# A change to a kernel

A Trainium2 kernel in raw Bass. Each change is traced through the code before it is run; then its result is given, and at the end why.

## The inputs

From the reference program:

~~~python
kernel_name = 'mk_sandwich_d1_jaxref_r4_2c6490'
~~~

The reference program's inputs, by name, type and shape:

~~~text
L0_attn_hidden_states: float32 [2, 2048, 512]
L0_attn_Wq: float32 [2048, 512]
L0_attn_bq: float32 [2048]
L0_attn_Wk: float32 [512, 512]
L0_attn_bk: float32 [512]
L0_attn_Wv: float32 [512, 512]
L0_attn_bv: float32 [512]
L0_attn_Wo: float32 [512, 2048]
L0_ffn_wg: float32 [32, 512]
L0_ffn_w1: float32 [32, 512, 192]
L0_ffn_v1: float32 [32, 512, 192]
L0_ffn_w2: float32 [32, 192, 512]
~~~

## The kernel

This version passes the check below. Parts that the changes do not touch are left out, as marked.

~~~python
import concourse.bass as bass
from concourse import mybir
from contextlib import ExitStack
BATCH, SEQ, HID = 2, 2048, 512
HEADS, KV_HEADS, HEAD_DIM = 16, 4, 128
EXPERTS, TOP_K, FFN = 32, 8, 192
P = 128
TOKENS = BATCH * SEQ
TILES = TOKENS // P
BATCH_TILES = SEQ // P
KC = HID // P
GROUP = HEADS // KV_HEADS
CHUNKS = HEADS // GROUP
ATTN_EPS, NORM_EPS = 1e-6, 1e-5
W_COL, ID_COL, ROW = HID, HID + EXPERTS, HID + EXPERTS + 4
PAIR = 2 * P
SPARE = 2 * P
PAGE = 2 * P
TRASH = TOKENS
UP = 2 * FFN
W13 = KC * UP
W2H, W2L, W2X = 2 * W13, 2 * W13 + HID, 2 * W13 + 2 * HID
WSET = 2 * W13 + 3 * HID
WSETS = 4
PAGES = TOKENS * TOP_K // P + EXPERTS
EXTRA = PAGES
MAX_TILES = PAGES + 2
RING = 4
RAW_N = W13 + 2 * HID
FSTEPS = TOKENS // PAIR
PIECES = [(k * UP, UP) for k in range(KC)] + [(W13, HID), (W13 + HID, HID)]
FRING = 8
XRING = 14
FOUT = 4
def layer(nc, x_in, wkv_in, bq_in, bkv_in, wq_in, wo_in, wg_in, w13_in, w2_in, out):
    f32, f32r, i32, u32 = mybir.dt.float32, mybir.dt.float32r, mybir.dt.int32, mybir.dt.uint32
    ALU, ACT, AX = mybir.AluOpType, mybir.ActivationFunctionType, mybir.AxisListType
    sorted_dram = nc.dram_tensor("sorted_rows", ((PAGES + 1) * PAGE, ROW), f32, kind="Internal").ap()
    pages_dram = nc.dram_tensor("page_list", (TILES, EXPERTS, 2), f32, kind="Internal").ap()
    acc_dram = nc.dram_tensor("moe_sum", (TOKENS + SPARE, HID), f32, kind="Internal").ap()
    x2_dram = nc.dram_tensor("after_attention", (TOKENS, HID), f32, kind="Internal").ap()
    ctx = ExitStack()
    with ctx:
        def sb(name, shape, dt=f32):
            return ctx.enter_context(nc.sbuf_tensor(name, shape, dt))
        def sem(name):
            return ctx.enter_context(nc.semaphore(name))
        def wait(eng, s, v):
            if not (isinstance(v, int) and v <= 0):
                eng.wait_ge(s, v)
        def stand(eng):
            eng.sem_inc(s_stood, 1)
        WB = sb("WB", [P, 2 * KC * HEADS * HEAD_DIM + 2 * HEADS * HID], f32r)
        NQ, NM = KC * HEADS * HEAD_DIM, HEADS * HID
# ... lines 55 to 60 left out
        XHF, XLF, SHF, SLF = [sb(name, [P, 2 * HID], f32r) for name in ("XH", "XL", "SH", "SL")]
        XH, XL, SH, SL = [t[:, :].rearrange("p (i k n) -> p i k n", i=2, k=KC) for t in (XHF, XLF, SHF, SLF)]
        RAW = sb("RAW", [P, RAW_N])
        raw2 = [RAW[:, 1024 * i:1024 * (i + 1)] for i in range(2)]
        XF = sb("X", [P, 2 * HID])
        X = XF[:, :].rearrange("p (i n) -> p i n", i=2)
        XN = sb("XN", [P, HID])
        LATE = sb("LATE", [P, RAW_N])
        XRES = LATE[:, 0:2 * HID].rearrange("p (i n) -> p i n", i=2)
        row = LATE[:, 2 * HID:4 * HID].rearrange("p (i n) -> p i n", i=2)
        ksum1 = LATE[:, 4 * HID:5 * HID]
        BIG = sb("BIG", [P, 4112])
# ... lines 73 to 82 left out
        XR, SG, HX, TAIL = 0, 2 * ROW, 2 * ROW + 2 * FFN, ROW - W_COL
        WR = HX + 4 * P
        xr = BIG[:, XR:SG].rearrange("p (i n) -> p i n", i=2)
        hx = BIG[:, HX:WR].rearrange("p (i n) -> p i n", i=2)
        PADROW = WR + RING * TAIL
        padrow = BIG[:, PADROW:PADROW + 2 * ROW].rearrange("p (b n) -> p b n", b=2)
        COMPARE, COMPARES = PADROW + 2 * ROW, 3
        same = [BIG[:, COMPARE + i * MAX_TILES:COMPARE + (i + 1) * MAX_TILES] for i in range(COMPARES)]
        yb = X
        bq = sb("bq", [P, HEADS * HEAD_DIM])
# ... lines 93 to 111 left out
        mhalf = sb("mhalf", [P, 1])
# ... lines 113 to 130 left out
        AT, ES = MAX_TILES + 2, 4 * EXPERTS
        tn = bq[:, 0:ES].rearrange("p (i n) -> p i n", i=4)
        step = bq[:, ES:ES + 2 * EXPERTS].rearrange("p (i n) -> p i n", i=2)
        table = bq[0:1, 2 * ES:2 * ES + 3 * EXPERTS].bitcast(i32).rearrange("p (i n) -> p i n", i=3)
        pair_n = bq[0:1, 3 * ES:3 * ES + 1].bitcast(i32)
        listed = bq[:, 3 * ES + 2:3 * ES + 2 + 2 * TILES // 4].rearrange("p (k j) -> p k j", j=2)
        at_listed = bq[:, 3 * ES + 32:3 * ES + 32 + TILES // 4]
        fours = bq[:, 3 * ES + 64:3 * ES + 64 + EXPERTS]
        iota_g = bq[:, 4 * ES:4 * ES + MAX_TILES]
        at_tile = bq[0:1, 7 * ES:7 * ES + 3 * AT].bitcast(i32).rearrange("p (i n) -> p i n", i=3)
# ... lines 141 to 160 left out
        PS = ctx.enter_context(nc.psum_tensor("bank", [P, 8 * HID], f32))
        bank = [PS[:, i * HID:(i + 1) * HID] for i in range(8)]
# ... lines 163 to 165 left out
        ET, EU, EH, ED = 0, 2 * HID, 4 * HID, 6 * HID
        raws = [RAW, LATE]
# ... lines 168 to 171 left out
        s_whi, s_wlo = sem("weights_high"), sem("weights_low")
# ... lines 173 to 197 left out
        s_pst, s_pld = sem("page_list_stored"), sem("page_list_loaded")
        s_pcmp, s_pmm, s_notep = sem("page_compare"), sem("page_sums"), sem("page_step")
        s_col, s_cmp, s_tmm, s_tiles = sem("expert_columns"), sem("tile_compare"), sem("tile_sums"), sem("tile_table_ready")
        s_ewr, s_ehi, s_elo = [sem("ew_loaded0"), sem("ew_loaded1")], sem("ew_high"), sem("ew_low")
        s_pad0 = sem("padding_ready")
        s_fill, s_fillx = [sem("pads_filled0"), sem("pads_filled1")], sem("spare_page_filled")
        s_ld = [sem("rows_loaded0"), sem("rows_loaded1")]
        s_wr, s_T, s_exh, s_exl = sem("row_tails"), sem("e_transposed"), sem("e_high"), sem("e_low")
# ... lines 206 to 214 left out
        def pairs_of(lo, hi, eng, body):
            with eng.Fori(lo // 2, hi // 2) as p:
                body(2 * p, 0)
                body(2 * p + 1, 1)
        A_PLAN = [(0, 2), (2, 16), (16, 18), (18, 32)]
        B_PLAN = [(0, 6), (6, 16), (16, 20), (20, 30), (30, 36)]
        def run_a(eng, body):
            for lo, hi in A_PLAN:
                if hi - lo > 6:
                    pairs_of(lo, hi, eng, body)
                else:
                    for u in range(lo, hi):
                        body(u, u % 2)
        def run_b(eng, body):
            for lo, hi in B_PLAN:
                if hi - lo > 7:
                    pairs_of(lo, hi, eng, lambda t, s, b=lo // BATCH_TILES: body(t, s, b))
                else:
                    for t in range(lo, hi):
                        body(t, t % 2, min(t // BATCH_TILES, 1))
        def live(t, lag=0):
            return not isinstance(t, int) or 0 <= t - lag < TILES
        def each_expert(eng, body):
            eng.wait_ge(s_tabd, 1)
            def one(e, q):
                n = eng.value_load(table[0:1, 0, bass.ds(e, 1)], min_val=1, max_val=TOKENS // P + 1)
                first = eng.value_load(table[0:1, 1, bass.ds(e, 1)], min_val=0, max_val=MAX_TILES)
                body(e, q, first, n)
                return first + n
            with eng.Fori(0, EXPERTS // WSETS - 1) as r:
                for q in range(WSETS):
                    one(r * WSETS + q, q)
            for e in range(EXPERTS - WSETS, EXPERTS):
                total = one(e, e % WSETS)
            return total
        def at(base, parity, size, n):
            return bass.ds(parity * size + base, n)
        def load_weights(eng, e, i):
            to = raws[i]
            eng.dma_start(to[:, 0:W13], w13_in[bass.ds(e, 1), :, :].rearrange("a p n -> p (a n)")).then_inc(s_ewr[i], 16)
            eng.dma_start(to[:, W13:W13 + HID], w2_in[bass.ds(e, 1), 0:P, :].rearrange("a p n -> p (a n)")).then_inc(s_ewr[i], 16)
            eng.dma_start(to[:, W13 + HID:RAW_N], w2_in[bass.ds(e, 1), P:FFN, :].to_broadcast((2, FFN - P, HID))).then_inc(s_ewr[i], 16)
        def moe_sp(sp):
            def fill_pads(e, i):
                row = sp.value_load(table[0:1, 2, bass.ds(e, 1)], min_val=0, max_val=PAGES * PAGE)
                sp.dma_start(sorted_dram[bass.ds(row, P), :], padrow[:, 0, :]).then_inc(s_fill[i], 16)
            def load_rows(g, s):
                row = sp.value_load(at_tile[0:1, 2, bass.ds(g + 2, 1)], min_val=0, max_val=PAGES * PAGE)
                sp.wait_ge(s_T, g + 1)
                sp.wait_ge(s_wr, g + 1)
                stand(sp)
                sp.dma_start(xr[:, s, :], sorted_dram[bass.ds(row, P), :]).then_inc(s_ld[s], 16)
            def load_x2(f, r):
                sp.dma_start(fx[:, bass.ds(r, 1), :, :].rearrange("p a j n -> p (a j) n"),
                             x2_dram[bass.ds(f * PAIR, PAIR), :].rearrange("(j p) n -> p j n", p=P)).then_inc(s_fx, 16)
# ... lines 270 to 290 left out
            def pair(p, fill=False):
                for s in range(2):
                    g = 2 * p + s
                    if fill:
                        sp.wait_ge(s_fill[s], 16 * p + 16)
                        stand(sp)
                    load_rows(g, s)
                    if fill:
                        fill_pads(g + 2, s)
# ... lines 300 to 306 left out
            total = sp.value_load(pair_n[0:1, 0:1], min_val=TOKENS * TOP_K // P // 2, max_val=PAGES // 2)
            with sp.Fori(EXPERTS // 2 - 1, total) as p:
                pair(p)
            load_rows(2 * total, 0)
            pairs = sp.value_load(pair_n[0:1, 0:1], min_val=TOKENS * TOP_K // P // 2, max_val=PAGES // 2)
            for i in range(2):
                sp.wait_ge(s_add[i], 16 * pairs + 16)
                stand(sp)
            def load(f, r):
                sp.dma_start(fa[:, r, :, :], acc_dram[bass.ds(f * PAIR, PAIR), :].rearrange("(j p) n -> p j n", p=P)).then_inc(s_fl[r], 16)
            def store(f, r):
                sp.wait_ge(s_fo, f + 1)
                sp.dma_start(out[bass.ds(f * PAIR, PAIR), :].rearrange("(j p) n -> p j n", p=P), fn[:, r, :, :]).then_inc(s_fst[r], 16)
            for f in range(FRING):
                load(f, f)
# ... lines 322 to 329 left out
        def moe_pe(pe):
# ... lines 331 to 343 left out
            last.then_inc(s_tmm, 1)
            def rows_t(g, s, p):
                pe.wait_ge(s_ld[s], 16 * p + 16)
                pe.wait_ge(s_exl, g)
                for k in range(KC):
                    last = nc.tensor.transpose(et[s][:, k * P:(k + 1) * P], xr[:, s, k * P:(k + 1) * P], ident[:, :])
                last.then_inc(s_T, 1)
            def up(g, s, off):
                pe.wait_ge(s_exl, g + 2)
                pe.wait_ge(s_h, g + 1)
                for k in range(KC):
                    wh = WB[:, bass.ds(off + k * UP, UP)]
                    wl = WB[:, bass.ds(off + (W13 + k * UP), UP)]
                    nc.tensor.matmul(eu[s][:, 0:UP], XL[:, s, k, :], wh, start=k == 0, stop=False)
                    nc.tensor.matmul(eu[s][:, 0:UP], XH[:, s, k, :], wh, start=False, stop=False)
                    last = nc.tensor.matmul(eu[s][:, 0:UP], XH[:, s, k, :], wl, start=False, stop=k == KC - 1)
                last.then_inc(s_U, 1)
            def act_t(g, s):
                pe.wait_ge(s_h, g + 3)
                pe.wait_ge(s_hl, g + 2)
                for c in range(2):
                    last = nc.tensor.transpose(eh[s][:, c * P:(c + 1) * P], hx[:, s, c * P:(c + 1) * P], ident[:, :])
                last.then_inc(s_H, 1)
            def down(g, s, off):
                pe.wait_ge(s_hl, g + 4)
                pe.wait_ge(s_y, g + 3)
                w2h, w2l, w2x = [WB[:, bass.ds(off + o, HID)] for o in (W2H, W2L, W2X)]
                nc.tensor.matmul(ed[s], SL[:, s, 0, :], w2h, start=True, stop=False)
                nc.tensor.matmul(ed[s], SH[:, s, 0, :], w2h, start=False, stop=False)
                nc.tensor.matmul(ed[s], SH[:, s, 0, :], w2l, start=False, stop=False)
                nc.tensor.matmul(ed[s], SL[:, s, 1, :], w2x, start=False, stop=False)
                nc.tensor.matmul(ed[s], SH[:, s, 1, :], w2x, start=False, stop=True).then_inc(s_D, 1)
            def slot_at(i):
                return pe.value_load(at_tile[0:1, 0, bass.ds(i, 1)], min_val=0, max_val=(WSETS - 1) * WSET)
            pe.wait_ge(s_ld[0], 16)
            for k in range(KC):
                last = nc.tensor.transpose(et[0][:, k * P:(k + 1) * P], xr[:, 0, k * P:(k + 1) * P], ident[:, :])
            last.then_inc(s_T, 1)
            pe.wait_ge(s_tiles, 1)
            pairs = pe.value_load(pair_n[0:1, 0:1], min_val=TOKENS * TOP_K // P // 2, max_val=PAGES // 2)
            with pe.Fori(0, pairs) as p:
                for s in range(2):
                    g = 2 * p + s
                    before, now = slot_at(g), slot_at(g + 2)
                    rows_t(g + 1, 1 - s, p + s)
                    up(g, s, now)
                    act_t(g - 1, 1 - s)
                    down(g - 2, s, before)
            total = 2 * pairs
            act_t(total - 1, 1)
            down(total - 2, 0, slot_at(total))
            down(total - 1, 1, slot_at(total + 1))
        def moe_act(act):
            act.sem_inc(s_y, 2)
            def weights_high(e, q, i, piece):
                if piece == 0:
                    act.wait_ge(s_ewr[i], (e - i) * 24 + 48)
                src, n = PIECES[piece]
                to = q * WSET + (src if src < W13 else W2H if src == W13 else W2X)
                nc.scalar.activation(WB[:, to:to + n], raws[i][:, src:src + n], ACT.Copy).then_inc(s_ehi, 1)
            def rows_high(g, parity):
                act.wait_ge(s_T, g + 3)
                act.wait_ge(s_U, g)
                nc.scalar.activation(XHF[:, at(0, parity, HID, HID)], PS[:, at(ET, parity, HID, HID)], ACT.Copy).then_inc(s_exh, 1)
            def silu(g, parity):
                act.wait_ge(s_U, g + 2)
                act.wait_ge(s_h, g + 1)
                nc.scalar.activation(BIG[:, at(SG, parity, FFN, FFN)], PS[:, at(EU, parity, HID, FFN)], ACT.Silu).then_inc(s_sg, 1)
            def act_high(g, parity):
                act.wait_ge(s_H, g + 3)
                act.wait_ge(s_D, g + 2)
                nc.scalar.activation(SHF[:, at(0, parity, HID, 2 * P)], PS[:, at(EH, parity, HID, 2 * P)], ACT.Copy).then_inc(s_hh, 1)
            def evacuate(g, parity):
                act.wait_ge(s_D, g + 4)
                act.wait_ge(s_yf, g + 3)
                nc.scalar.activation(XF[:, at(0, parity, HID, HID)], PS[:, at(ED, parity, HID, HID)], ACT.Copy).then_inc(s_y, 1)
            act.wait_ge(s_ex, TILES)
            nc.scalar.activation(negmax[:, :], mhalf[:, :], ACT.Silu)
            act.wait_ge(s_q, 4 * TILES)
            for e in range(2):
                for piece in range(len(PIECES)):
                    weights_high(e, e, e, piece)
            act.wait_ge(s_elo, 1)
            load_weights(act, 2, 0)
            act.wait_ge(s_T, 3)
            nc.scalar.activation(XHF[:, 0:HID], PS[:, ET:ET + HID], ACT.Copy).then_inc(s_exh, 1)
            def body(e, q, first, n):
                def tile(g):
                    same = g & 1
                    other = (g + 1) & 1
                    rows_high(g + 1, other)
                    silu(g, same)
                    act_high(g - 1, other)
                    evacuate(g - 2, same)
                with act.Fori(0, n) as i:
                    tile(first + i)
                if not (isinstance(e, int) and e + 3 >= EXPERTS):
                    act.wait_ge(s_elo, e + 2)
                    stand(act)
                    load_weights(act, e + 3, (q + 1) % 2)
                if not (isinstance(e, int) and e + 2 >= EXPERTS):
                    for piece in range(len(PIECES)):
                        weights_high(e + 2, (q + 2) % WSETS, q % 2, piece)
            total = each_expert(act, body)
            act_high(total - 1, 1)
            evacuate(total - 2, 0)
            evacuate(total - 1, 1)
# ... lines 451 to 461 left out
        def moe_dve(dve):
            dve.wait_ge(s_rk, 2 * TILES)
            dve.wait_ge(s_posf, TILES)
            tab = [0]
            def done(inst):
                tab[0] += 1
                inst.then_inc(s_tab, 1)
            def settled():
                dve.wait_ge(s_tab, tab[0])
            dve.wait_ge(s_plist, 2 * TILES)
# ... lines 472 to 489 left out
            done(nc.vector.scalar_tensor_tensor(odd[:, 1:2], odd[:, 0:1], -2.0, total, ALU.mult, ALU.add))
            done(nc.vector.tensor_copy(step[:, 1, 1:EXPERTS], tn[:, 2, 0:EXPERTS - 1]))
            done(nc.vector.memset(step[:, 1, 0:1], 0.0))
            done(nc.vector.memset(step[:, 0, :], float(WSET)))
            settled()
            done(nc.vector.tensor_tensor(tn[:, 3, :], tn[:, 3, :], tn[:, 2, :], ALU.subtract))
            done(nc.vector.memset(step[:, 0, :].rearrange("p (r q) -> p r q", q=WSETS)[:, :, 0:1], float((1 - WSETS) * WSET)))
            done(nc.vector.tensor_tensor(odd[:, 2:3], odd[:, 0:1], odd[:, 1:2], ALU.add))
            settled()
            done(nc.vector.memset(step[:, 0, 0:1], 0.0))
            done(nc.vector.tensor_tensor(tn[:, 2, EXPERTS - 1:EXPERTS], tn[:, 2, EXPERTS - 1:EXPERTS], odd[:, 1:2], ALU.add))
            settled()
            nc.vector.tensor_copy(table[:, 0:2, :], tn[0:1, 2:4, :])
            nc.vector.tensor_copy(pair_n[:, :], odd[0:1, 2:3]).then_inc(s_tabd, 1)
            for i, (which, src) in enumerate(((ident[:, 0:EXPERTS], step[:, 0, :]), (ident[:, 0:EXPERTS], step[:, 1, :]), (fours, tn[:, 3, :]),
                                              (ident[:, 0:EXPERTS], iota_e[:, :]))):
# ... lines 506 to 519 left out
            dve.wait_ge(s_pmm, steps - COMPARES + 1)
            nc.vector.tensor_scalar(same[steps % COMPARES], iota_g[:, :], col[:, 2:3], None, ALU.is_equal).then_inc(s_pcmp, 1)
            dve.wait_ge(s_pcmp, steps + 1)
            nc.vector.tensor_scalar(iota_g[:, :], iota_g[:, :], col[:, 2:3], None, ALU.is_ge).then_inc(s_cmp, 1)
            dve.wait_ge(s_tmm, 1)
            nc.vector.memset(at_tile[:, :, 0:2], 0)
            for i in range(2):
                nc.vector.tensor_copy(at_tile[:, i, 2:2 + MAX_TILES], bank[6 + i][0:1, 0:MAX_TILES])
            dve.wait_ge(s_pmm, steps + 1)
            nc.vector.tensor_scalar(at_tile[:, 2, 2:2 + MAX_TILES], bank[5][0:1, 0:MAX_TILES], float(PAGE), None, ALU.mult).then_inc(s_tiles, 1)
            dve.wait_ge(s_o, 4 * TILES)
            nc.vector.memset(SH[:, 0, 0:2, :].bitcast(f32), 0.0)
# ... lines 532 to 536 left out
            dve.sem_inc(s_hl, 2)
            dve.sem_inc(s_wr, 2)
            dve.sem_inc(s_aid, 1)
            def weights_low(e, q, i, piece):
                dve.wait_ge(s_ehi, len(PIECES) * e + piece + 1)
                w = WB[:, q * WSET:(q + 1) * WSET]
                src, n = PIECES[piece]
                if src < W13:
                    low, high, rows = w[:, W13 + src:W13 + src + n], w[:, src:src + n], slice(0, P)
                elif src == W13:
                    low, high, rows = w[:, W2L:W2L + n], w[:, W2H:W2H + n], slice(0, P)
                else:
                    low, high, rows = w[64:P, W2X:W2X + n], w[64:P, W2X:W2X + n], slice(64, P)
                last = nc.vector.tensor_tensor(low, raws[i][rows, src:src + n], high.bitcast(f32), ALU.subtract)
                if piece + 1 == len(PIECES):
                    last.then_inc(s_elo, 1)
            def tail_at(g):
                return ((g + RING) & (RING - 1)) * TAIL
            def rows_low(g, parity):
                dve.wait_ge(s_T, g + 3)
                dve.wait_ge(s_aid, g)
                nc.vector.tensor_copy(BIG[:, bass.ds(tail_at(g) + WR, TAIL)], BIG[:, at(XR + W_COL, parity, ROW, TAIL)]).then_inc(s_wr, 1)
                dve.wait_ge(s_exh, g + 1)
                nc.vector.tensor_tensor(XLF[:, at(0, parity, HID, HID)], PS[:, at(ET, parity, HID, HID)],
                                        XHF[:, at(0, parity, HID, HID)].bitcast(f32), ALU.subtract).then_inc(s_exl, 1)
            def gate(g, parity, e):
                dve.wait_ge(s_sg, g + 1)
                dve.wait_ge(s_H, g + 1)
                dve.wait_ge(s_wr, g + 3)
                w = BIG[:, bass.ds(tail_at(g) + e + WR, 1)]
                nc.vector.scalar_tensor_tensor(BIG[:, at(HX, parity, 2 * P, P)], BIG[:, at(SG, parity, FFN, P)], w,
                                               PS[:, at(EU + FFN, parity, HID, P)], ALU.mult, ALU.mult)
                shape, twice = (P, 2, FFN - P), "p (a n) -> p a n"
                nc.vector.scalar_tensor_tensor(BIG[:, at(HX + P, parity, 2 * P, P)].rearrange(twice, a=2),
                                               BIG[:, at(SG + P, parity, FFN, FFN - P)].rearrange(twice, a=1).to_broadcast(shape), w,
                                               PS[:, at(EU + FFN + P, parity, HID, FFN - P)].rearrange(twice, a=1).to_broadcast(shape),
                                               ALU.mult, ALU.mult).then_inc(s_h, 1)
            def act_low(g, parity):
                dve.wait_ge(s_hh, g + 2)
                nc.vector.tensor_tensor(SLF[:, at(0, parity, HID, 2 * P)], PS[:, at(EH, parity, HID, 2 * P)],
                                        SHF[:, at(0, parity, HID, 2 * P)].bitcast(f32), ALU.subtract).then_inc(s_hl, 1)
            def add_index(g, parity):
                dve.wait_ge(s_yf, g + 3)
                nc.vector.tensor_copy(aidx[:, at(0, parity, 1, 1)], BIG[:, bass.ds(tail_at(g) + (WR + ID_COL - W_COL), 1)]).then_inc(s_aid, 1)
            for e in range(2):
                for piece in range(len(PIECES)):
                    weights_low(e, e, e, piece)
            dve.wait_ge(s_T, 3)
            nc.vector.tensor_copy(BIG[:, WR:WR + TAIL], BIG[:, XR + W_COL:XR + ROW]).then_inc(s_wr, 1)
            dve.wait_ge(s_exh, 1)
            nc.vector.tensor_tensor(XLF[:, 0:HID], PS[:, ET:ET + HID], XHF[:, 0:HID].bitcast(f32), ALU.subtract).then_inc(s_exl, 1)
            def body(e, q, first, n):
                def tile(g):
                    same = g & 1
                    other = (g + 1) & 1
                    rows_low(g + 1, other)
                    gate(g, same, e)
                    act_low(g - 1, other)
                    add_index(g - 2, same)
                with dve.Fori(0, n) as i:
                    tile(first + i)
                if not (isinstance(e, int) and e + 2 >= EXPERTS):
                    for piece in range(len(PIECES)):
                        weights_low(e + 2, (q + 2) % WSETS, q % 2, piece)
            total = each_expert(dve, body)
            act_low(total - 1, 1)
            add_index(total - 2, 0)
            add_index(total - 1, 1)
            def stats(f, r):
                dve.wait_ge(s_fl[r], (f - r) * (16 // FRING) + 16)
                for j in range(2):
                    nc.vector.bn_stats(fbs[:, r, j, :], fa[:, r, j, :]).then_inc(s_fbs, 1)
            def aggregate(f, r):
                dve.wait_ge(s_fbs, 2 * f + 2)
                stand(dve)
                for j in range(2):
                    nc.vector.bn_aggr(fmv[:, r, j, :], fbs[:, r, j, :]).then_inc(s_fmv, 1)
            def shift(f, r):
                dve.wait_ge(s_frs, f + 1)
                nc.vector.scalar_tensor_tensor(fnm[:, r, :], fmv[:, r, :, 0], -1.0, frs[:, r, :], ALU.mult, ALU.mult).then_inc(s_fnm, 1)
            def add(f):
                dve.wait_ge(s_fn, f + 1)
                if f % XRING == 0:
                    dve.wait_ge(s_fx, 16 * min(f + XRING, FSTEPS))
                nc.vector.tensor_tensor(fn[:, f % FOUT, :, :], fx[:, f % XRING, :, :], fn[:, f % FOUT, :, :], ALU.add).then_inc(s_fo, 1)
# ... lines 622 to 662 left out
            def load_x(u, s, t):
                wait(sp, s_xn, u - 1)
                sp.dma_start(X[:, s, :], x_in[bass.ds(t * P, P), :]).then_inc(s_x[s], 16)
# ... lines 666 to 703 left out
            def load_wo(b):
                for c in range(HEADS // 2):
                    if b == 0 and c < 2:
                        sp.wait_ge(s_wlo, KC + 15 + c)
                    else:
                        sp.wait_ge(s_m, HEADS * b + 2 * c - 2)
                    sp.dma_start(raw2[c % 2].rearrange("p (a n) -> p a n", a=2),
                                 wo_in[2 * c:2 * c + 2, :, :].rearrange("a p n -> p a n")).then_inc(s_raw[c % 2], 16)
# ... lines 712 to 740 left out
            def split_matmuls(ps, terms, start=True, stop=True, inc=None):
                for i, (w, m) in enumerate(terms):
                    last = nc.tensor.matmul(ps, w, m, start=start and i == 0, stop=stop and i == len(terms) - 1)
                return last
            def three(wh, wl, mh, ml):
                return [(wl, mh), (wh, ml), (wh, mh)]
            def t_x(u, s, du=1):
                pe.wait_ge(s_xn, u + 1)
                wait(pe, s_xl, u)
                if isinstance(u, int) and u in (TILES + 2, TILES + BATCH_TILES + 2):
                    pe.wait_ge(s_ktc, 1 + (u - TILES) // BATCH_TILES)
                for k in range(KC):
                    last = nc.tensor.transpose(pt[:, k * P:(k + 1) * P], XN[:, k * P:(k + 1) * P], ident[:, :])
                last.then_inc(s_xt, 1)
# ... lines 755 to 767 left out
            def kv_clear(b):
                wait(pe, s_kvev, b)
                for i in range(2):
                    nc.tensor.matmul(pkv[i][:, :], zero[:, 0:P], zero, start=True, stop=False, skip_group_check=True)
            def kv_add(u, s, stop=False):
                pe.wait_ge(s_sk, u + 1)
                pe.wait_ge(s_vx, u + 1)
                n = HEAD_DIM + 1
                for h in range(KV_HEADS):
                    last = nc.tensor.matmul(pkv[h // 2][:, (h % 2) * 256:(h % 2) * 256 + n], sk[:, s, h * P:(h + 1) * P],
                                            vx[:, s, h, 0:n], start=False, stop=stop, skip_group_check=True)
                last.then_inc(s_acc, 1)
            def a_body(u, s):
                kv_tile(u, s)
                if isinstance(u, int) and u == 0:
                    return
                if isinstance(u, int) and u in (1, 17):
                    kv_clear(u // 16)
                kv_add(u - 1, 1 - s, stop=isinstance(u, int) and u == 16)
# ... lines 787 to 872 left out
            def x_high(u, s, free, at_least):
                act.wait_ge(s_xt, u + 1)
                wait(act, free, at_least)
                nc.scalar.activation(XH[:, s, :, :].rearrange("p k n -> p (k n)"), pt[:, :], ACT.Copy).then_inc(s_xh, 1)
            def x_norm(u, s):
                act.wait_ge(s_rs, u + 1)
                wait(act, s_xt, u)
                nc.scalar.activation(XN[:, :], X[:, s, :], ACT.Identity, bias=nmr[:, 0:1], scale=rs[:, 0:1]).then_inc(s_xn, 1)
            def w_high(dst, src, sem_loaded, value):
                act.wait_ge(sem_loaded, value)
                nc.scalar.activation(dst, src, ACT.Copy).then_inc(s_whi, 1)
# ... lines 884 to 904 left out
            def kv_out(b):
                act.wait_ge(s_acc, BATCH_TILES * (b + 1))
                for i in range(2):
                    last = nc.scalar.activation(kvs[b][:, 2 * i:2 * i + 2, :],
                                                pkv[i][:, :].rearrange("p (h n) -> p h n", h=2)[:, :, 0:HEAD_DIM + 1], ACT.Copy)
                last.then_inc(s_kvev, 1)
# ... lines 911 to 921 left out
            def fold(b):
                act.wait_ge(s_kt, b + 1)
                nc.scalar.activation(kvt[:, :, :].rearrange("p h n -> p (h n)"), pt[:, :], ACT.Copy).then_inc(s_ktc, 1)
                for h in range(HEADS):
                    act.wait_ge(s_m, HEADS * b + h + 1)
                    nc.scalar.activation(m_hi[:, h * HID:(h + 1) * HID], pq[h % 2][:, :], ACT.Copy).then_inc(s_mhi, 1)
# ... lines 928 to 991 left out
            def mean_var(src, slot, s_stats, s_out, n, s_used):
                wait(dve, s_used, n - 1)
                nc.vector.bn_stats(bst[:, slot, :], src).then_inc(s_stats, 1)
                dve.wait_ge(s_stats, n)
                stand(dve)
                nc.vector.bn_aggr(mv[:, slot, :], bst[:, slot, :]).then_inc(s_out, 1)
            def x_stats(u, s, loads):
                dve.wait_ge(s_x[s], 16 * loads)
                mean_var(X[:, s, :], 0, s_bs, s_mv, u + 1, s_rs)
            def x_low(u, s):
                dve.wait_ge(s_xh, u + 1)
                hi = XH[:, s, :, :].rearrange("p k n -> p (k n)")
                nc.vector.tensor_tensor(XL[:, s, :, :].rearrange("p k n -> p (k n)"), pt[:, :], hi.bitcast(f32),
                                        ALU.subtract).then_inc(s_xl, 1)
            def w_low(lo, hi, src, n):
                dve.wait_ge(s_whi, n)
                nc.vector.tensor_tensor(lo, src, hi.bitcast(f32), ALU.subtract).then_inc(s_wlo, 1)
# ... lines 1009 to 1052 left out
            def fold(b):
                for h in range(HEADS):
                    dve.wait_ge(s_mhi, HEADS * b + h + 1)
                    cols = slice(h * HID, (h + 1) * HID)
                    nc.vector.tensor_tensor(m_lo[:, cols], pq[h % 2][:, :], m_hi[:, cols].bitcast(f32), ALU.subtract).then_inc(s_mlo, 1)
            def norm_rec(j, i, b, c):
                dve.wait_ge(s_sq, j + 1)
                for h in range(GROUP):
                    cols = slice(h * P, (h + 1) * P)
                    nc.vector.tensor_tensor_reduce(prod[:, cols], e[:, i, cols], ksumb[b][:, c * P:(c + 1) * P], 1.0, ATTN_EPS,
                                                   ALU.mult, ALU.add, nrm[:, h:h + 1]).then_inc(s_red, 1)
                dve.wait_ge(s_red, GROUP * j + GROUP)
                nc.vector.reciprocal(rec[:, i, :], nrm[:, :]).then_inc(s_rec, 1)
# ... lines 1066 to 1087 left out
            def ranks(t):
                dve.wait_ge(s_rank, t + 1)
                wait(dve, s_pf, t)
                wait(dve, s_used, t)
                nc.vector.scalar_tensor_tensor(rank[:, :], pr[:, 64:64 + EXPERTS], 1.0 / PAGE, used[:, :], ALU.mult, ALU.add).then_inc(s_rk, 1)
                wait(dve, s_need, t)
                nc.vector.scalar_tensor_tensor(carry[:, :], pr[:, 128:128 + EXPERTS], 1.0 / PAGE, used[:, :], ALU.mult, ALU.add).then_inc(s_rk, 1)
# ... lines 1095 to 1126 left out
            def last_pages(t):
                dve.wait_ge(s_notep, t + 1)
                dve.wait_ge(s_spot, 3 * t + 2)
                nc.vector.scalar_tensor_tensor(page0[:, :], plist[:, :, 1], 0.5, page0[:, :], ALU.add, ALU.max).then_inc(s_pages, 1)
            def list_places(t, s):
                wait(dve, s_id, 2 * t)
                nc.vector.tensor_copy(srow[:, s, ID_COL:ID_COL + 1], idf[:, :]).then_inc(s_id, 1)
                dve.wait_ge(s_id, 2 * t + 1)
                nc.vector.tensor_scalar(idf[:, :], idf[:, :], float(P), None, ALU.add).then_inc(s_id, 1)
                dve.wait_ge(s_posf, t + 1)
                nc.vector.tensor_scalar(pos[:, s, :], posf[:, :], float(PAGE), None, ALU.mult).then_inc(s_pos, 1)
# ... lines 1138 to 1187 left out
            def add_rows(s, rows):
                nc.gpsimd.indirect_dma_start(acc_dram[:, :], bass.IndirectOffsetOnAxis(aidx[:, s:s + 1], 0), rows, None,
                                             compute_op=ALU.add).then_inc(s_add[s], 16)
# ... lines 1191 to 1219 left out
            def pages_needed(t):
                pool.wait_ge(s_rk, 2 * t + 2)
                wait(pool, s_used, t)
                wait(pool, s_plist, 2 * t)
                wait(pool, s_notep, t)
                stand(pool)
                nc.gpsimd.tensor_scalar(need[:, :], carry[:, :], 0.0, None, ALU.is_gt).then_inc(s_need, 1)
            def note_pages(t, s):
                pool.wait_ge(s_page, t + 1)
                wait(pool, s_pst, 16 * t)
                wait(pool, s_pages, t)
                nc.gpsimd.tensor_tensor(pages[:, :], pages[:, :], need[:, :], ALU.add).then_inc(s_plist, 1)
                nc.gpsimd.tensor_tensor(plist[:, :, 1], page[:, s, :], need[:, :], ALU.mult).then_inc(s_notep, 1)
                pool.wait_ge(s_plist, 2 * t + 1)
                pool.wait_ge(s_notep, t + 1)
                nc.gpsimd.tensor_tensor(plist[:, :, 0], pages[:, :], need[:, :], ALU.mult).then_inc(s_plist, 1)
# ... lines 1236 to 1274 left out
def kernel(**inputs):
# ... lines 1276 to 1294 left out
    args = [nc.dram_tensor(k, v.shape, mybir.dt.from_np(v.dtype), kind="ExternalInput").ap() for k, v in arrays.items()]
    out = nc.dram_tensor("out", (TOKENS, HID), mybir.dt.float32, kind="ExternalOutput").ap()
    x, wkv, bq, bkv, wq, wo, wg, w13, w2 = args
# ... lines 1298 to 1301 left out
~~~

## The check

Each version is built for the chip and then run in the instruction-level simulator with its race detector on. The run must end, and the outputs must be finite and agree with the reference within bounds. A version can fail by a data race, a semaphore race, a deadlock, NaN or inf, wrong values, a read of memory that it has not written, or a refusal by the build. The simulator fills memory that was never written with NaN and refuses most reads of bytes that still belong to an earlier tile.

## Change 1, to the kernel above

~~~diff
--- before.py
+++ after.py
@@ -19,16 +19,19 @@
 TRASH = TOKENS
 UP = 2 * FFN
 W13 = KC * UP
-W2H, W2L, W2X = 2 * W13, 2 * W13 + HID, 2 * W13 + 2 * HID
-WSET = 2 * W13 + 3 * HID
+W2H, W2X = W13, W13 + HID
+RAW_N = W13 + 2 * HID
+LOW = RAW_N
+W2L = LOW + W13
+WSET = LOW + W13 + HID
+PIECE = HID
+LOW_PIECES, HIGH_PIECES = 4, 5
 WSETS = 4
 PAGES = TOKENS * TOP_K // P + EXPERTS
 EXTRA = PAGES
 MAX_TILES = PAGES + 2
 RING = 4
-RAW_N = W13 + 2 * HID
 FSTEPS = TOKENS // PAIR
-PIECES = [(k * UP, UP) for k in range(KC)] + [(W13, HID), (W13 + HID, HID)]
 FRING = 8
 XRING = 14
 FOUT = 4
@@ -131,7 +134,9 @@
         AT, ES = MAX_TILES + 2, 4 * EXPERTS
         tn = bq[:, 0:ES].rearrange("p (i n) -> p i n", i=4)
         step = bq[:, ES:ES + 2 * EXPERTS].rearrange("p (i n) -> p i n", i=2)
-        table = bq[0:1, 2 * ES:2 * ES + 3 * EXPERTS].bitcast(i32).rearrange("p (i n) -> p i n", i=3)
+        marks = XN[:, 0:EXPERTS]
+        table = bq[0:1, 2 * ES:2 * ES + 4 * EXPERTS].bitcast(i32).rearrange("p (i n) -> p i n", i=4)
+        words = bq[0:1, 7 * ES - 2 * EXPERTS:7 * ES].rearrange("p (i n) -> p i n", i=2)
         pair_n = bq[0:1, 3 * ES:3 * ES + 1].bitcast(i32)
         listed = bq[:, 3 * ES + 2:3 * ES + 2 + 2 * TILES // 4].rearrange("p (k j) -> p k j", j=2)
         at_listed = bq[:, 3 * ES + 32:3 * ES + 32 + TILES // 4]
@@ -198,7 +203,8 @@
         s_pst, s_pld = sem("page_list_stored"), sem("page_list_loaded")
         s_pcmp, s_pmm, s_notep = sem("page_compare"), sem("page_sums"), sem("page_step")
         s_col, s_cmp, s_tmm, s_tiles = sem("expert_columns"), sem("tile_compare"), sem("tile_sums"), sem("tile_table_ready")
-        s_ewr, s_ehi, s_elo = [sem("ew_loaded0"), sem("ew_loaded1")], sem("ew_high"), sem("ew_low")
+        s_ewr = [sem("ew_loaded0"), sem("ew_loaded1")]
+        s_eh, s_ehx, s_elo = sem("ew_high_piece"), sem("ew_high_all"), sem("ew_low_all")
         s_pad0 = sem("padding_ready")
         s_fill, s_fillx = [sem("pads_filled0"), sem("pads_filled1")], sem("spare_page_filled")
         s_ld = [sem("rows_loaded0"), sem("rows_loaded1")]
@@ -234,12 +240,13 @@
                         body(t, t % 2, min(t // BATCH_TILES, 1))
         def live(t, lag=0):
             return not isinstance(t, int) or 0 <= t - lag < TILES
-        def each_expert(eng, body):
+        def each_expert(eng, row, ready, body):
             eng.wait_ge(s_tabd, 1)
             def one(e, q):
-                n = eng.value_load(table[0:1, 0, bass.ds(e, 1)], min_val=1, max_val=TOKENS // P + 1)
-                first = eng.value_load(table[0:1, 1, bass.ds(e, 1)], min_val=0, max_val=MAX_TILES)
-                body(e, q, first, n)
+                word = eng.value_load(table[0:1, row, bass.ds(e, 1)], min_val=512 + 32768, max_val=8 * 32768 - 1)
+                first, n, m = word & 511, (word >> 9) & 63, word >> 15
+                ready(e, q)
+                body(e, q, first, n, m)
                 return first + n
             with eng.Fori(0, EXPERTS // WSETS - 1) as r:
                 for q in range(WSETS):
@@ -251,9 +258,11 @@
             return bass.ds(parity * size + base, n)
         def load_weights(eng, e, i):
             to = raws[i]
-            eng.dma_start(to[:, 0:W13], w13_in[bass.ds(e, 1), :, :].rearrange("a p n -> p (a n)")).then_inc(s_ewr[i], 16)
-            eng.dma_start(to[:, W13:W13 + HID], w2_in[bass.ds(e, 1), 0:P, :].rearrange("a p n -> p (a n)")).then_inc(s_ewr[i], 16)
-            eng.dma_start(to[:, W13 + HID:RAW_N], w2_in[bass.ds(e, 1), P:FFN, :].to_broadcast((2, FFN - P, HID))).then_inc(s_ewr[i], 16)
+            for part, src in ((to[:, 0:W13], w13_in[bass.ds(e, 1), :, :]), (to[:, W13:W13 + HID], w2_in[bass.ds(e, 1), 0:P, :]),
+                              (to[0:FFN - P, W13 + HID:RAW_N], w2_in[bass.ds(e, 1), P:FFN, :])):
+                eng.dma_start(part, src.rearrange("a p n -> p (a n)")).then_inc(s_ewr[i], 16)
+        def converts(e):
+            return not isinstance(e, int) or e + 2 < EXPERTS
         def moe_sp(sp):
             def fill_pads(e, i):
                 row = sp.value_load(table[0:1, 2, bass.ds(e, 1)], min_val=0, max_val=PAGES * PAGE)
@@ -307,7 +316,8 @@
             total = sp.value_load(pair_n[0:1, 0:1], min_val=TOKENS * TOP_K // P // 2, max_val=PAGES // 2)
             with sp.Fori(EXPERTS // 2 - 1, total) as p:
                 pair(p)
-            load_rows(2 * total, 0)
+            for s in range(2):
+                load_rows(2 * total + s, s)
             pairs = sp.value_load(pair_n[0:1, 0:1], min_val=TOKENS * TOP_K // P // 2, max_val=PAGES // 2)
             for i in range(2):
                 sp.wait_ge(s_add[i], 16 * pairs + 16)
@@ -348,12 +358,14 @@
                 for k in range(KC):
                     last = nc.tensor.transpose(et[s][:, k * P:(k + 1) * P], xr[:, s, k * P:(k + 1) * P], ident[:, :])
                 last.then_inc(s_T, 1)
-            def up(g, s, off):
+            def up(g, s, e, off):
+                pe.wait_ge(s_elo, e + 1)
+                stand(pe)
                 pe.wait_ge(s_exl, g + 2)
                 pe.wait_ge(s_h, g + 1)
                 for k in range(KC):
                     wh = WB[:, bass.ds(off + k * UP, UP)]
-                    wl = WB[:, bass.ds(off + (W13 + k * UP), UP)]
+                    wl = WB[:, bass.ds(off + (LOW + k * UP), UP)]
                     nc.tensor.matmul(eu[s][:, 0:UP], XL[:, s, k, :], wh, start=k == 0, stop=False)
                     nc.tensor.matmul(eu[s][:, 0:UP], XH[:, s, k, :], wh, start=False, stop=False)
                     last = nc.tensor.matmul(eu[s][:, 0:UP], XH[:, s, k, :], wl, start=False, stop=k == KC - 1)
@@ -373,8 +385,10 @@
                 nc.tensor.matmul(ed[s], SH[:, s, 0, :], w2l, start=False, stop=False)
                 nc.tensor.matmul(ed[s], SL[:, s, 1, :], w2x, start=False, stop=False)
                 nc.tensor.matmul(ed[s], SH[:, s, 1, :], w2x, start=False, stop=True).then_inc(s_D, 1)
-            def slot_at(i):
-                return pe.value_load(at_tile[0:1, 0, bass.ds(i, 1)], min_val=0, max_val=(WSETS - 1) * WSET)
+            def experts_at(i):
+                word = pe.value_load(at_tile[0:1, 0, bass.ds(i, 1)], min_val=0, max_val=64 * EXPERTS - 1)
+                now, before = word & (EXPERTS - 1), word >> 6
+                return now, (now & (WSETS - 1)) * WSET, (before & (WSETS - 1)) * WSET
             pe.wait_ge(s_ld[0], 16)
             for k in range(KC):
                 last = nc.tensor.transpose(et[0][:, k * P:(k + 1) * P], xr[:, 0, k * P:(k + 1) * P], ident[:, :])
@@ -384,23 +398,22 @@
             with pe.Fori(0, pairs) as p:
                 for s in range(2):
                     g = 2 * p + s
-                    before, now = slot_at(g), slot_at(g + 2)
+                    e, now, before = experts_at(g)
                     rows_t(g + 1, 1 - s, p + s)
-                    up(g, s, now)
+                    up(g, s, e, now)
                     act_t(g - 1, 1 - s)
                     down(g - 2, s, before)
             total = 2 * pairs
+            rows_t(total + 1, 1, pairs)
             act_t(total - 1, 1)
-            down(total - 2, 0, slot_at(total))
-            down(total - 1, 1, slot_at(total + 1))
+            down(total - 2, 0, experts_at(total)[2])
+            down(total - 1, 1, experts_at(total + 1)[2])
         def moe_act(act):
             act.sem_inc(s_y, 2)
-            def weights_high(e, q, i, piece):
-                if piece == 0:
-                    act.wait_ge(s_ewr[i], (e - i) * 24 + 48)
-                src, n = PIECES[piece]
-                to = q * WSET + (src if src < W13 else W2H if src == W13 else W2X)
-                nc.scalar.activation(WB[:, to:to + n], raws[i][:, src:src + n], ACT.Copy).then_inc(s_ehi, 1)
+            def weights_high(q, i, at_piece):
+                return nc.scalar.activation(WB[:, bass.ds(at_piece + q * WSET, PIECE)], raws[i][:, bass.ds(at_piece, PIECE)], ACT.Copy)
+            def all_high(e):
+                nc.scalar.activation(marks[:, bass.ds(e, 1)], mhalf[:, :], ACT.Copy).then_inc(s_ehx, 1)
             def rows_high(g, parity):
                 act.wait_ge(s_T, g + 3)
                 act.wait_ge(s_U, g)
@@ -421,30 +434,43 @@
             nc.scalar.activation(negmax[:, :], mhalf[:, :], ACT.Silu)
             act.wait_ge(s_q, 4 * TILES)
             for e in range(2):
-                for piece in range(len(PIECES)):
-                    weights_high(e, e, e, piece)
-            act.wait_ge(s_elo, 1)
-            load_weights(act, 2, 0)
+                act.wait_ge(s_ewr[e], 48)
+                for piece in range(HIGH_PIECES):
+                    weights_high(e, e, piece * PIECE).then_inc(s_eh, 1)
+                all_high(e)
+                if e == 0:
+                    act.wait_ge(s_elo, 1)
+                    load_weights(act, 2, 0)
             act.wait_ge(s_T, 3)
             nc.scalar.activation(XHF[:, 0:HID], PS[:, ET:ET + HID], ACT.Copy).then_inc(s_exh, 1)
-            def body(e, q, first, n):
-                def tile(g):
+            act.wait_ge(s_T, 4)
+            nc.scalar.activation(XHF[:, HID:2 * HID], PS[:, ET + HID:ET + 2 * HID], ACT.Copy).then_inc(s_exh, 1)
+            def ready(e, q):
+                if not isinstance(e, int) or e + 3 < EXPERTS:
+                    act.wait_ge(s_elo, e + 2)
+                    stand(act)
+                    load_weights(act, e + 3, (q + 1) % 2)
+                if converts(e):
+                    act.wait_ge(s_ewr[q % 2], (e - q % 2) * 24 + 96)
+                    stand(act)
+            def body(e, q, first, n, m):
+                to, i = (q + 2) % WSETS, q % 2
+                def tile(g, k):
                     same = g & 1
                     other = (g + 1) & 1
-                    rows_high(g + 1, other)
                     silu(g, same)
                     act_high(g - 1, other)
                     evacuate(g - 2, same)
-                with act.Fori(0, n) as i:
-                    tile(first + i)
-                if not (isinstance(e, int) and e + 3 >= EXPERTS):
-                    act.wait_ge(s_elo, e + 2)
-                    stand(act)
-                    load_weights(act, e + 3, (q + 1) % 2)
-                if not (isinstance(e, int) and e + 2 >= EXPERTS):
-                    for piece in range(len(PIECES)):
-                        weights_high(e + 2, (q + 2) % WSETS, q % 2, piece)
-            total = each_expert(act, body)
+                    rows_high(g + 2, same)
+                    if converts(e):
+                        weights_high(to, i, (k & (LOW_PIECES - 1)) * PIECE).then_inc(s_eh, 1)
+                with act.Fori(0, n) as k:
+                    tile(first + k, k)
+                if converts(e):
+                    with act.Fori(m, HIGH_PIECES) as k:
+                        weights_high(to, i, k * PIECE)
+                    all_high(e + 2)
+            total = each_expert(act, 0, ready, body)
             act_high(total - 1, 1)
             evacuate(total - 2, 0)
             evacuate(total - 1, 1)
@@ -462,6 +488,21 @@
         def moe_dve(dve):
             dve.wait_ge(s_rk, 2 * TILES)
             dve.wait_ge(s_posf, TILES)
+            def weights_low(q, i, at_piece):
+                at_high = at_piece + q * WSET
+                return nc.vector.tensor_tensor(WB[:, bass.ds(at_high + LOW, PIECE)], raws[i][:, bass.ds(at_piece, PIECE)],
+                                               WB[:, bass.ds(at_high, PIECE)].bitcast(f32), ALU.subtract)
+            def last_low(q, i):
+                at_high = slice(q * WSET + W2X, q * WSET + W2X + HID)
+                nc.vector.tensor_tensor(WB[64:P, at_high], raws[i][0:64, W13 + HID:RAW_N], WB[0:64, at_high].bitcast(f32),
+                                        ALU.subtract).then_inc(s_elo, 1)
+            def first_low(e):
+                for piece in range(LOW_PIECES):
+                    dve.wait_ge(s_eh, HIGH_PIECES * e + piece + 1)
+                    weights_low(e, e, piece * PIECE)
+                dve.wait_ge(s_ehx, e + 1)
+                last_low(e, e)
+            first_low(0)
             tab = [0]
             def done(inst):
                 tab[0] += 1
@@ -490,16 +531,20 @@
             done(nc.vector.scalar_tensor_tensor(odd[:, 1:2], odd[:, 0:1], -2.0, total, ALU.mult, ALU.add))
             done(nc.vector.tensor_copy(step[:, 1, 1:EXPERTS], tn[:, 2, 0:EXPERTS - 1]))
             done(nc.vector.memset(step[:, 1, 0:1], 0.0))
-            done(nc.vector.memset(step[:, 0, :], float(WSET)))
+            done(nc.vector.memset(step[:, 0, :], 1.0))
             settled()
             done(nc.vector.tensor_tensor(tn[:, 3, :], tn[:, 3, :], tn[:, 2, :], ALU.subtract))
-            done(nc.vector.memset(step[:, 0, :].rearrange("p (r q) -> p r q", q=WSETS)[:, :, 0:1], float((1 - WSETS) * WSET)))
             done(nc.vector.tensor_tensor(odd[:, 2:3], odd[:, 0:1], odd[:, 1:2], ALU.add))
             settled()
             done(nc.vector.memset(step[:, 0, 0:1], 0.0))
             done(nc.vector.tensor_tensor(tn[:, 2, EXPERTS - 1:EXPERTS], tn[:, 2, EXPERTS - 1:EXPERTS], odd[:, 1:2], ALU.add))
             settled()
-            nc.vector.tensor_copy(table[:, 0:2, :], tn[0:1, 2:4, :])
+            done(nc.vector.scalar_tensor_tensor(tn[0:1, 0, :], tn[0:1, 2, :], 512.0, tn[0:1, 3, :], ALU.mult, ALU.add))
+            for i in range(2):
+                done(nc.vector.tensor_scalar(words[:, i, :], tn[0:1, 2, :], float(HIGH_PIECES - 1 - i), 32768.0, ALU.min, ALU.mult))
+            settled()
+            for i in range(2):
+                nc.vector.tensor_tensor(table[:, i, :], words[:, i, :], tn[0:1, 0, :], ALU.add)
             nc.vector.tensor_copy(pair_n[:, :], odd[0:1, 2:3]).then_inc(s_tabd, 1)
             for i, (which, src) in enumerate(((ident[:, 0:EXPERTS], step[:, 0, :]), (ident[:, 0:EXPERTS], step[:, 1, :]), (fours, tn[:, 3, :]),
                                               (ident[:, 0:EXPERTS], iota_e[:, :]))):
@@ -522,9 +567,13 @@
             dve.wait_ge(s_pcmp, steps + 1)
             nc.vector.tensor_scalar(iota_g[:, :], iota_g[:, :], col[:, 2:3], None, ALU.is_ge).then_inc(s_cmp, 1)
             dve.wait_ge(s_tmm, 1)
-            nc.vector.memset(at_tile[:, :, 0:2], 0)
-            for i in range(2):
-                nc.vector.tensor_copy(at_tile[:, i, 2:2 + MAX_TILES], bank[6 + i][0:1, 0:MAX_TILES])
+            nc.vector.memset(at_tile[:, 1:3, 0:2], 0)
+            nc.vector.tensor_copy(at_tile[:, 1, 2:2 + MAX_TILES], bank[7][0:1, 0:MAX_TILES])
+            done(nc.vector.tensor_copy(iota_g[0:1, :], bank[6][0:1, 0:MAX_TILES]))
+            settled()
+            nc.vector.tensor_copy(at_tile[:, 0, 0:2], iota_g[0:1, 0:2])
+            nc.vector.scalar_tensor_tensor(at_tile[:, 0, 2:MAX_TILES], iota_g[0:1, 0:MAX_TILES - 2], 64.0, iota_g[0:1, 2:MAX_TILES], ALU.mult, ALU.add)
+            nc.vector.tensor_scalar(at_tile[:, 0, MAX_TILES:AT], iota_g[0:1, MAX_TILES - 2:MAX_TILES], 64.0, None, ALU.mult)
             dve.wait_ge(s_pmm, steps + 1)
             nc.vector.tensor_scalar(at_tile[:, 2, 2:2 + MAX_TILES], bank[5][0:1, 0:MAX_TILES], float(PAGE), None, ALU.mult).then_inc(s_tiles, 1)
             dve.wait_ge(s_o, 4 * TILES)
@@ -537,19 +586,6 @@
             dve.sem_inc(s_hl, 2)
             dve.sem_inc(s_wr, 2)
             dve.sem_inc(s_aid, 1)
-            def weights_low(e, q, i, piece):
-                dve.wait_ge(s_ehi, len(PIECES) * e + piece + 1)
-                w = WB[:, q * WSET:(q + 1) * WSET]
-                src, n = PIECES[piece]
-                if src < W13:
-                    low, high, rows = w[:, W13 + src:W13 + src + n], w[:, src:src + n], slice(0, P)
-                elif src == W13:
-                    low, high, rows = w[:, W2L:W2L + n], w[:, W2H:W2H + n], slice(0, P)
-                else:
-                    low, high, rows = w[64:P, W2X:W2X + n], w[64:P, W2X:W2X + n], slice(64, P)
-                last = nc.vector.tensor_tensor(low, raws[i][rows, src:src + n], high.bitcast(f32), ALU.subtract)
-                if piece + 1 == len(PIECES):
-                    last.then_inc(s_elo, 1)
             def tail_at(g):
                 return ((g + RING) & (RING - 1)) * TAIL
             def rows_low(g, parity):
@@ -578,27 +614,37 @@
             def add_index(g, parity):
                 dve.wait_ge(s_yf, g + 3)
                 nc.vector.tensor_copy(aidx[:, at(0, parity, 1, 1)], BIG[:, bass.ds(tail_at(g) + (WR + ID_COL - W_COL), 1)]).then_inc(s_aid, 1)
-            for e in range(2):
-                for piece in range(len(PIECES)):
-                    weights_low(e, e, e, piece)
-            dve.wait_ge(s_T, 3)
-            nc.vector.tensor_copy(BIG[:, WR:WR + TAIL], BIG[:, XR + W_COL:XR + ROW]).then_inc(s_wr, 1)
-            dve.wait_ge(s_exh, 1)
-            nc.vector.tensor_tensor(XLF[:, 0:HID], PS[:, ET:ET + HID], XHF[:, 0:HID].bitcast(f32), ALU.subtract).then_inc(s_exl, 1)
-            def body(e, q, first, n):
-                def tile(g):
+            first_low(1)
+            for i in range(2):
+                dve.wait_ge(s_T, 3 + i)
+                nc.vector.tensor_copy(BIG[:, WR + i * TAIL:WR + (i + 1) * TAIL], BIG[:, XR + i * ROW + W_COL:XR + (i + 1) * ROW]).then_inc(s_wr, 1)
+                dve.wait_ge(s_exh, 1 + i)
+                half = slice(i * HID, (i + 1) * HID)
+                nc.vector.tensor_tensor(XLF[:, half], PS[:, ET + i * HID:ET + (i + 1) * HID], XHF[:, half].bitcast(f32),
+                                        ALU.subtract).then_inc(s_exl, 1)
+            def ready(e, q):
+                pass
+            def body(e, q, first, n, m):
+                to, i = (q + 2) % WSETS, q % 2
+                def tile(g, k):
                     same = g & 1
                     other = (g + 1) & 1
-                    rows_low(g + 1, other)
                     gate(g, same, e)
                     act_low(g - 1, other)
                     add_index(g - 2, same)
-                with dve.Fori(0, n) as i:
-                    tile(first + i)
-                if not (isinstance(e, int) and e + 2 >= EXPERTS):
-                    for piece in range(len(PIECES)):
-                        weights_low(e + 2, (q + 2) % WSETS, q % 2, piece)
-            total = each_expert(dve, body)
+                    rows_low(g + 2, same)
+                    if converts(e):
+                        dve.wait_ge(s_eh, g + (2 * HIGH_PIECES + 1))
+                        weights_low(to, i, (k & (LOW_PIECES - 1)) * PIECE)
+                with dve.Fori(0, n) as k:
+                    tile(first + k, k)
+                if converts(e):
+                    dve.wait_ge(s_ehx, e + 3)
+                    stand(dve)
+                    with dve.Fori(m, LOW_PIECES) as k:
+                        weights_low(to, i, k * PIECE)
+                    last_low(to, i)
+            total = each_expert(dve, 1, ready, body)
             act_low(total - 1, 1)
             add_index(total - 2, 0)
             add_index(total - 1, 1)
~~~

### Trace

1. Hunks in order.
   - Constants: W2H=1536, W2X=2048, RAW_N=LOW=2560, W2L=4096, WSET=4608 (as before). PIECE=512, with 4 low and 5 high pieces.
   - `marks` on XN[:,0:32]; `table` grows to four rows; `words` is added in bq.
   - Semaphores: s_ehi becomes s_eh and s_ehx; s_elo stays.
   - `each_expert` reads one packed word. `load_weights` drops the copy into rows 64:128.
   - SP loads one more tile. PE waits on s_elo, unpacks experts, and adds `rows_t(total + 1, 1, pairs)`.
   - ACT and DVE convert weights inside the tile loop and prepare rows two tiles ahead.
   - `at_tile` row 0 now packs expert numbers.

2. Weight layout. High pieces k=0..4 cover 0:2560 of both raw and set, which is w13, w2 top, w2 rest. Low pieces 0..3 land at 2560:4608, and piece 3 at 2560+1536=4096=W2L. `up` reads LOW + k*UP and ends at 2560+1536=4096. Every range matches its reader.

3. Does `last_low` keep the W2X contents? It writes WB[64:P] from `raws[i][0:64, ...]` minus `WB[0:64, at_high]`. Both SBUF inputs start in quadrant 0, so the two-quadrant hang of the Trainium skill's VectorE page does not arise. The result equals the old lower half. It runs after `dve.wait_ge(s_ehx, ...)`, which follows piece 4 on ACT, a strict FIFO.

4. What does ACT read in rows 64:128 of piece 4? `raws[i][:, bass.ds(at_piece, PIECE)]` spans all 128 rows, but the load now fills only `to[0:FFN - P, W13 + HID:RAW_N]`, which is 64 rows. For LATE these columns are `ksum1`, read over all partitions by norm_rec through a list not printed. For RAW 2048:2560 the printed alias raw2 stops at 2048; other users could sit in lines 73 to 82 or later, left out. The garbage itself reaches only WB[64:P, W2X], which `last_low` overwrites before PE is released by s_elo, so values survive. Whether RAW was written there earlier stays open on the printed lines.

5. Bit packing. `first` is at most 290 < 512, n at most 34 < 64, and m = min(n,4) or min(n,3). The largest word is about 131072+17408+290, exact in fp32 and below 262143; the smallest is 32768+512, equal to min_val. tn[0:1,0] and `words` are each separated by `settled()`. In bq, table is 256:384 with pair_n at 384; words is 832:896, iota_g ends at 802 and at_tile starts at 896. No printed overlap.

6. Tile table. step row 0 is 1 except a zero at e=0, so bank 6 gives the expert index. Columns 0..1 hold e(0), e(1); column j holds 64*e(j-2)+e(j); the last two hold 64*e. At g=0, before=0. `experts_at(total)[2]` is e(total-2). The maximum is 2015 ≤ 2047. iota_g row 0 is overwritten after `dve.wait_ge(s_tmm, 1)`, so PE has finished reading it.

7. Conversion counts. The pre-loop gives s_eh=10. Tile g adds one, and DVE waits for g+11, exactly tile g's increment. For n=1: ACT does piece 0 then 1..4; DVE does 0 then 1..3. For n=6: ACT does 0,1,2,3,0,1 then 4; DVE repeats piece 3 with the same value. Can ACT rewrite piece 0 at k=4 while DVE still reads it from k=0? silu(g) waits `s_h, g + 1`, which with the offset implied by act_t's `g + 3` means gate(g-2). That gate is after DVE's k=0 conversion, so the rewrite is ordered.

8. Set reuse. During expert e, set (q+2)%4 belonged to e-2. Before the first weights_high, evacuate(first-2) has waited for down(first-2). Expert e-1 has at least one tile, so every tile of e-2 is at most first-2. PE matmuls complete in order, so the overwrite is safe.

9. Raw buffers. `load_weights(act, e + 3, (q + 1) % 2)` follows `s_elo ≥ e+2`, so expert e+1 is fully converted out of that buffer. The ewr wait for e=0 is 96 (two loads of 48), and for e=29 is 768 = 16 loads × 48. The wait takes the full DMA count each time. Nothing else is in flight on that semaphore.

10. Two tiles ahead, tile g.
   - rows_high(g+2) waits T ≥ g+5, produced by rows_t(g+2) at the head of PE trip g+1, and U ≥ g+2, which is up(g).
   - To reach trip g+1 PE needs act_low(g-2), in DVE tile g-1. No cycle.
   - rows_low(g+2) waits aid ≥ g+2, the count just after add_index(g-2), which also frees its tail slot (g+2)&3.
   - Pre-loop: T ≥ 4 needs rows_t(1) in PE trip 0, gated by s_exl ≥ 1, the offset implied by up's g+2.

11. Last tiles. rows_high(total+1) needs a transpose, and `rows_t(total + 1, 1, pairs)` supplies it. Its s_ld[1] wait 16*pairs+16 equals pairs+1 loads, the last from `load_rows(2 * total + s, s)`. The at_tile index is at most 288+3=291, the last of 292. up is never run on these tiles.

12. s_elo and deadlock. up(g) needs e+1, given in DVE's tail of expert e-2. That tail needs s_ehx from ACT's tail of e-2, and rows_low(last+2), transposed in PE trip last+1 before its `up`, which needs only expert e-1's weights. The chain always points backwards.

13. `first_low(0)` now precedes the table on DVE. It depends on ACT after s_q and ewr[0]. The SP line that loads expert 0 is left out, so whether it could wait on s_tabd cannot be seen. WB sets 0 and 1 end at 9216, within the 16384 columns sized for the query weights; the split itself is left out.

14. Weighing. The printed counts, sets, slots and the tail agree. The riskiest new access is ACT's copy of raw rows 64:128 of piece 4. Its values are closed by `last_low` before s_elo, though the earlier writer in RAW is unseen; a NaN or unwritten read would be the first failure met. The forecast is a pass.

Verdict before the run: it passes the check (chance of passing: 70 in 100).

### Result

The version failed with a data race.

~~~text
RaceCondition: Single-core race (core 0)
WRITE(WB) without proper synchronization with prior op WRITE(WB) which is DVE instruction #3258, but this WRITE is only synchronized with DVE instructions through #3255.
Prior Instruction I-10349 : DVE TensorTensor out=[dt.float32r@WB_set:R[DVE_tmp_10368][[32768, 128], [1, 512]]] in=[dt.float32@LATE_set:R[DVE_tmp_10356][[2560, 128], [1, 512]], dt.float32@WB_set:R[DVE_tmp_10362][[32768, 128], [1, 512]]] op=AluOpType.subtract 
Current Instruction I-10387 : DVE TensorTensor out=[dt.float32r@WB_set:R[DVE_tmp_10404][[32768, 128], [1, 512]]] in=[dt.float32@LATE_set:R[DVE_tmp_10392][[2560, 128], [1, 512]], dt.float32@WB_set:R[DVE_tmp_10398][[32768, 128], [1, 512]]] op=AluOpType.subtract 
~~~

## Trying a fix

The message names two VectorE writes of one WB range, both reading LATE. They fit `weights_low` in the tile loop (#3258) and in the tail. The change's DVE `m` is min(n, 3), so the tail always redoes piece 3. With n = 4 or 8, the last tile wrote piece 3 too. In that tile, `rows_low` waits for `s_aid` at g + 2: the preset 1 plus g + 1 calls of `add_index`, hence this tile's. That call fits #3255; the tail copy, `rows_low`'s subtraction and `weights_low` follow as #3256 to #3258. `s_ehx` does not cover the last. A repair can put an awaited increment behind that write. Moving the conversion before `add_index` does so with existing counts. ACT's tail writes only piece 4 there, so it has no such overlap.

~~~diff
--- before.py
+++ after.py
@@ -632,9 +632,9 @@
                     gate(g, same, e)
                     act_low(g - 1, other)
-                    add_index(g - 2, same)
-                    rows_low(g + 2, same)
                     if converts(e):
                         dve.wait_ge(s_eh, g + (2 * HIGH_PIECES + 1))
                         weights_low(to, i, (k & (LOW_PIECES - 1)) * PIECE)
+                    add_index(g - 2, same)
+                    rows_low(g + 2, same)
                 with dve.Fori(0, n) as k:
                     tile(first + k, k)
~~~

The `s_aid` wait in `rows_low` now also covers the piece just written, so the tail may rewrite it. The new risk is a cycle: DVE waits for `s_eh` before `add_index(g - 2)`. ACT's tile g needs the transpose of g + 2, which needs only DVE's tile g - 1, and additions up to g - 4, so none appears. No count changes. A later race in the experts not yet reached remains possible, but a pass is likelier. Chance of passing: 80 in 100.

The patched version passed the check.

The run bears out that an order was missing between the last tile's write and the tail's. It does not test each account of #3255 separately, and the patched version was not run on a chip. "The tail always redoes piece 3" is false for n below 4, where the tail writes it for the first time. The patch cures the fault; the second write remains. `add_index` and `rows_low` now stand behind the wait for ACT's high piece. The try's "additions up to g - 4" rests on the left-out lines that count `s_yf`; the printed lines alone do not prove it.

## Why change 1 failed

The rule behind the message is that two VectorE writes of the same bytes need a wait that covers the first, or an explicit drain, between them even when their values are equal. Before the change each low piece was converted once per expert, so no such pair stood together. By the code, both writes subtract the same high piece from the same raw piece, so either order leaves identical bytes. Only the checker objects (not run on a chip).

The trace in hindsight. Step 7 went wrong. It saw the event itself, "DVE repeats piece 3 with the same value", and closed it on equal values. It assumed that a repeated identical write on one engine needs no order.

The next question in that step, about ACT rewriting a piece that DVE still reads, was tested across engines. The DVE-to-DVE pair was not. Its example n=6 puts tiles k=4 and k=5 between the writes, and their `s_aid` waits order them. With 256 full tiles' worth of rows over 32 experts and at most 288 tiles, n averages 8 to 9, and n=8 ends at k=7, so 7 & 3 = 3 and the two writes are adjacent. The printed tile write has no `then_inc`, and in the failing version nothing that DVE waited for after it followed it.

Step 4's worry was not what the run reported, and the patched version keeps that access and passes. So step 14 named the wrong risk, and its forecast of a pass rested on the gap in step 7.

To carry over. When a capped or wrapped index makes a tail loop rewrite a piece that the main loop already wrote, look for a semaphore between the two writes, on the same engine and with equal values too, and test the trip count that puts them side by side.
